# A change to a kernel

A Trainium2 kernel in raw Bass. Each change is traced through the code before it is run; then its result is given, and at the end why.

## The inputs

The reference program's inputs, by name, type and shape:

~~~text
x: float32 [64, 64, 1024]
itok_B_78_3631: int32 [64]
itok_B_0_7: int32 [64]
itok_B_2182_4065: int32 [64]
_lenS: int32 [64]
L0_cond_log_dt: float32 [64]
L0_cond_C: float32 [64, 64, 2]
L0_cond_log_A_real: float32 [64, 64]
L0_cond_A_imag: float32 [64, 64]
L0_cond_D: float32 [64]
L1_cond_W_sess: float32 [8, 64, 128]
L1_cond_b_sess: float32 [8, 128]
L1_cond_W2: float32 [128, 64]
L1_cond_b2: float32 [64]
~~~

## The kernel

This version passes the check below. Parts that the changes do not touch are left out, as marked.

~~~python
import math
from contextlib import ExitStack
import concourse.bass as bass
from concourse import mybir
F32 = mybir.dt.float32
F32R = mybir.dt.float32r
I32 = mybir.dt.int32
F16 = mybir.dt.float16
ALU = mybir.AluOpType
ACT = mybir.ActivationFunctionType
B, C, T = 64, 64, 1024
N = 64
HID, SESS = 128, 8
P = 128
HALF = T // 2
CH = T // P
DUOS = CH // 2
SPLIT = CH - 3
RAD = 32
KPAD = T + P
QUAD = 4
ROUNDS = C // QUAD
AHEAD = 2
GROUP = 8
BODIES = C // GROUP
PAIRS = C // 2
PG = GROUP // 2
STEPS = 2 * PAIRS
LEAD = 3
MAGIC = 1.5 * 2.0 ** 23
TURN = 6.283185
INV_TURN = 1.0 / (2.0 * math.pi)
LN2_HI = 0.693359375
LN2_LO = math.log(2.0) - LN2_HI
def need(eng, sem, value):
    if isinstance(value, int) and value <= 0:
        return
    eng.wait_ge(sem, value)
def build_program(nc, x, len1, sid, len2, chans, log_dt, cc, log_a, a_imag, dskip, w_sess, b_sess, w2, b2, out):
    kr = nc.dram_tensor("kr", (C, KPAD), F32, kind="Internal").ap()
    xcd = nc.dram_tensor("xcd", (B, C, T), F32, kind="Internal").ap()
    wsd = nc.dram_tensor("wsd", (SESS, C, 2, HID), F32, kind="Internal").ap()
    xc_rows = xcd.rearrange("b c t -> (b c) t")
    out_rows = out.rearrange("b c t -> (b c) t")
    toeplitz = bass.AP(kr.tensor, 0, [[KPAD, C], [1, P], [1, T]])
    def chunk_rows(rows, q, h, g):
        view = bass.AP(rows.tensor, 0, [[2 * T, PAIRS], [T, 2], [P, 2], [C * T, B], [2 * P, DUOS], [1, P]])
        return view[bass.ds(q, 1), h, g ^ h].rearrange("q b m t -> (q b) m t")
    ctx = ExitStack()
    with ctx:
        def sb(name, shape, dt=F32):
            return ctx.enter_context(nc.sbuf_tensor(name, shape, dt))
        def sem(name):
            return ctx.enter_context(nc.semaphore(name))
        ident = sb("ident", [P, P])
# ... lines 56 to 83 left out
        exps_i = sb("exps_i", [P, 2, RAD], I32)
        exps = sb("exps", [P, 2, RAD])
        par = sb("par", [P, 4, C])
        phase = sb("phase", [P, 4])
        mag = sb("mag", [P, 2, C, RAD])
        turns = sb("turns", [P, 2, QUAD, RAD])
        nearest = sb("nearest", [P, 3, QUAD, RAD])
        wave = sb("wave", [P, 3, QUAD, RAD])
# ... lines 92 to 95 left out
        xin = sb("xin", [P, PG, 2, DUOS, P])
# ... lines 97 to 101 left out
        xf = sb("xf", [P, 2, 2, CH * B])
        yst = sb("yst", [P, 2, 2, DUOS, P])
        xc = sb("xc", [P, PG, T])
# ... lines 105 to 114 left out
        ps_t = ctx.enter_context(nc.psum_tensor("ps_t", [P, 2, 512], F32))
        ps_y = ctx.enter_context(nc.psum_tensor("ps_y", [P, 4, 512], F32))
        ps_k = ctx.enter_context(nc.psum_tensor("ps_k", [P, 2, 512], F32))
# ... lines 118 to 126 left out
        in_d = sem("in_d")
        ident_done = sem("ident_done")
        iota_done = sem("iota_done")
        d_zero = sem("d_zero")
        chain = sem("chain")
        abs_done = sem("abs_done")
        red_half = sem("red_half")
        sin_half = sem("sin_half")
        stack_done = sem("stack_done")
        par_t = sem("par_t")
        par_done = sem("par_done")
        mag_arg = sem("mag_arg")
        mag_done = sem("mag_done")
        maker = sem("maker")
        wave_arg = sem("wave_arg")
        wave_done = sem("wave_done")
        sum_done = sem("sum_done")
        e_done = sem("e_done")
# ... lines 145 to 152 left out
        x_loaded = [sem(f"x_loaded{n}") for n in range(PG)]
        w_loaded = [sem(f"w_loaded{n}") for n in range(PG)]
        w_first = sem("w_first")
        first_rows = [sem(f"first_rows{n}") for n in range(PG - 1)]
        xt_done = sem("xt_done")
        xh_done = sem("xh_done")
        xl_done = sem("xl_done")
        wh_done = sem("wh_done")
        wl_done = sem("wl_done")
        conv_done = sem("conv_done")
        y_done = sem("y_done")
        x_added = sem("x_added")
        y_stored = [sem(f"y_stored{n}") for n in range(2)]
        xc_loaded = [sem(f"xc_loaded{n}") for n in range(PG)]
        wb_loaded = [sem(f"wb_loaded{n}") for n in range(PG)]
        wb_zero = sem("wb_zero")
# ... lines 169 to 178 left out
        tmask_done = sem("tmask_done")
        z_done = sem("z_done")
        out_done = sem("out_done")
        stored = [sem(f"stored{n}") for n in range(2)]
        block = ctx.enter_context(nc.Block())
        def bodies_of(eng, body):
            body(0)
            with eng.Fori(1, BODIES - 1) as i:
                body(i)
            body(BODIES - 1)
        def steps_of(eng, step):
            for k in range(GROUP - LEAD, GROUP):
                step(-1, k)
            for k in range(GROUP):
                step(0, k)
            with eng.Fori(1, BODIES - 1) as i:
                for k in range(GROUP):
                    step(i, k)
            for k in range(GROUP):
                step(BODIES - 1, k)
        def makes(i):
            return not isinstance(i, int) or i < BODIES - 1
        def pair_exists(i, k):
            return not isinstance(i, int) or PG * i + k < PAIRS
        def exists(i, k):
            return not isinstance(i, int) or 0 <= GROUP * i + k < STEPS
        @block.sync
        def _(sp):
            sp.dma_start(ld[:], log_dt.rearrange("(h a) -> h a", a=1)).then_inc(in_ld, 16)
            sp.dma_start(la[:], log_a).then_inc(in_la, 16)
            def load_w(i, k):
                if k % 2 == 0:
                    sp.wait_ge(k_stored, i * 32 + (16 * (k // 2) + 16))
                src = toeplitz[bass.ds(i * GROUP + 2 * k, 2)].rearrange("h s c -> s h c")
                sp.dma_start(wf[:, 2 * (k % PG):2 * (k % PG) + 2, :], src).then_inc(w_loaded[k % PG], 16)
            def store_kernels(j):
                sp.wait_ge(krow_done, j + 1)
                sp.dma_start(kr[bass.ds(j * QUAD, QUAD), 0:T].rearrange("h (a b) -> h a b", b=RAD),
                             krow[:]).then_inc(k_stored, 16)
            def store_y(i, k):
                for h in range(2):
                    sp.wait_ge(x_added, i * GROUP + (2 * k + h + 1))
                    for g in range(2):
                        sp.dma_start(chunk_rows(xcd, i * PG + k, h, g), yst[g * B:(g + 1) * B, k % 2, h]
                                     ).then_inc(y_stored[k % 2], 16)
            def load_weights(i, k):
                for b in range(2):
                    s = sp.value_load(sids[0:1, bass.ds(i * GROUP + (2 * k + b), 1)], min_val=0, max_val=SESS - 1)
                    sp.dma_start(wb[b * C:(b + 1) * C, k % PG, b, :, :].bitcast(F32),
                                 wsd[bass.ds(s, 1)].rearrange("s c v n -> (s c) v n")).then_inc(wb_loaded[k % PG], 16)
            def load_first_x(k):
                for h in range(2):
                    for g in range(2):
                        sp.dma_start(xin[g * B:(g + 1) * B, k, h], chunk_rows(x, k, h, g)).then_inc(x_loaded[k], 16)
            load_first_x(0)
            sp.wait_ge(d_zero, 1)
            for q in range(QUAD):
                sp.dma_start(dplace[RAD * (q + 1) - 1:RAD * (q + 1), :, RAD - 1:RAD],
                             bass.AP(dskip.tensor, q, [[C, 1], [QUAD, ROUNDS], [1, 1]]),
                             allow_slow_non_contiguous=True).then_inc(in_d, 16)
            sp.dma_start(kr[:, T:KPAD], zrow[:]).then_inc(k_pad, 16)
            sp.dma_start(len1_i[:], bass.AP(len1.tensor, 0, [[0, 2], [1, B], [1, 1]])).then_inc(in_len1, 16)
            load_first_x(1)
            for n, v in enumerate((len2, chans, sid)):
                sp.dma_start(ints[:, n, :], bass.AP(v.tensor, 0, [[0, P], [1, B]])).then_inc(in_ints, 16)
            sp.dma_start(sids[:], sid.rearrange("(a b) -> a b", a=1)).then_inc(in_sids, 16)
            sp.dma_start(bs[:], b_sess).then_inc(in_late, 16)
            sp.dma_start(w2_s[:], w2).then_inc(in_late, 16)
            sp.dma_start(b2_col[:], bass.AP(b2.tensor, 0, [[0, 2], [1, C], [1, 1]])).then_inc(in_late, 16)
            sp.wait_ge(k_pad, 16)
            store_kernels(0)
# ... lines 250 to 255 left out
            def body1(i):
                for k in range(PG):
                    if isinstance(i, int) and i == 0 and k == PG - 1:
                        sp.wait_ge(ws_done, 1)
                        for v in range(2):
                            sp.dma_start(wsd[:, :, v, :].rearrange("s c n -> c s n"), ws_parts[:, :, v, :].bitcast(F32)
                                         ).then_inc(ws_stored, 16)
                        sp.wait_ge(in_sids, 16)
                    if isinstance(i, int) and i == BODIES - 1 and k == PG - 2:
                        sp.wait_ge(ws_stored, 32)
                        for n in range(PG):
                            load_weights(0, n)
                    if pair_exists(i, k + 2):
                        load_w(i, k + 2)
                    if not (isinstance(i, int) and (i == 0 and k == 0 or i == BODIES - 1 and k == PG - 1)):
                        store_y(i - (k == 0), (k - 1) % PG)
                    if k % 2 == 1 and makes(i):
                        store_kernels(i * 2 + (k // 2 + AHEAD))
            bodies_of(sp, body1)
            store_y(BODIES - 1, PG - 2)
            def load_rows(k, b, rows, done):
                sp.dma_start(xc[b * C + rows.start:b * C + rows.stop, k, :],
                             xc_rows[(2 * k + b) * C + rows.start:(2 * k + b) * C + rows.stop, :]).then_inc(done, 16)
            sp.wait_ge(y_stored[0], 64 * (PAIRS // 2))
            sp.wait_ge(y_stored[1], 64 * (PAIRS // 2 - 1))
            for k in range(PG - 1):
                for b in range(2):
                    load_rows(k, b, slice(0, C - 2), first_rows[k])
            store_y(BODIES - 1, PG - 1)
            def load_pair(i, k):
                need(sp, out_done, i * GROUP + (2 * (k - PG) + 2))
                sp.dma_start(xc[:, k % PG, :], xc_rows[bass.ds(i * (PG * P) + k * P, P), :]
                             ).then_inc(xc_loaded[k % PG], 16)
            def store_pair(i, k):
                sp.wait_ge(out_done, i * GROUP + (2 * k + 2))
                sp.dma_start(out_rows[bass.ds(i * (PG * P) + k * P, P), :], z[:, k % 2, :]
                             ).then_inc(stored[k % 2], 16)
            sp.wait_ge(y_stored[1], 64 * (PAIRS // 2))
            for k in range(PG - 1):
                load_rows(k, 0, slice(C - 2, C), first_rows[k])
                load_rows(k, 1, slice(C - 2, C), xc_loaded[k])
            load_pair(0, PG - 1)
            def body2(i):
                for k in range(PG):
                    if pair_exists(i, k + PG):
                        load_pair(i, k + PG)
                    if pair_exists(i, k + 1):
                        store_pair(i, k)
                    if pair_exists(i, k + PG):
                        load_weights(i, k + PG)
            bodies_of(sp, body2)
            for n in range(2):
                sp.wait_ge(out_done, STEPS - 1 + n)
                half = slice(n * HALF, (n + 1) * HALF)
                sp.dma_start(out_rows[(PAIRS - 1) * P:PAIRS * P, half], z[:, 1, half]).then_inc(stored[1 - n], 16)
            sp.wait_ge(stored[0], 16 * (PAIRS // 2 + 1))
            sp.wait_ge(stored[1], 16 * (PAIRS // 2))
        @block.gpsimd
        def _(pool):
            nc.gpsimd.memset(dplace[:], 0.0)
            nc.gpsimd.memset(zrow[:], 0.0).then_inc(d_zero, 1)
            nc.gpsimd.memset(ones[:], 1.0).then_inc(ident_done, 1)
            pool.wait_ge(ident_done, 1)
            nc.gpsimd.affine_select(out=ident[:], in_=ones[:], compare_op=ALU.is_equal, fill=0.0, base=0,
                                    pattern=[[-1, P]], channel_multiplier=1).then_inc(ident_done, 1)
            nc.gpsimd.iota(exps_i[:, 0, :], pattern=[[-1, RAD]], base=RAD - 1, channel_multiplier=0).then_inc(iota_done, 1)
            nc.gpsimd.iota(exps_i[:, 1, :], pattern=[[-RAD, RAD]], base=RAD * (RAD - 1),
                           channel_multiplier=0).then_inc(iota_done, 1)
            nc.gpsimd.iota(duo_i[:], pattern=[[2 * P, DUOS], [1, P]], base=0, channel_multiplier=0).then_inc(iota_done, 1)
            nc.gpsimd.iota(row_i, pattern=[[1, T]], base=0, channel_multiplier=0).then_inc(iota_done, 1)
            for n in range(2):
                pool.wait_ge(iota_done, 4 + n)
                nc.gpsimd.iota(chan_i[n * C:(n + 1) * C, :], pattern=[[0, 1]], base=0,
                               channel_multiplier=1).then_inc(iota_done, 1)
            pool.wait_ge(iota_done, 6)
            nc.gpsimd.iota(sess_i[:], pattern=[[0, 1]], base=0, channel_multiplier=1).then_inc(iota_done, 1)
            pool.wait_ge(par_done, 1)
            for own in (slice(0, AHEAD * QUAD), slice(AHEAD * QUAD, C)):
                count = own.stop - own.start
                nc.gpsimd.tensor_tensor(
                    mag[:, :, own, :], par[:, 1, own].unsqueeze(1).unsqueeze(3).to_broadcast([P, 2, count, RAD]),
                    exps[:].unsqueeze(2).to_broadcast([P, 2, count, RAD]), ALU.mult).then_inc(mag_arg, 1)
            pool.wait_ge(mag_arg, 2)
            for b in range(2):
                nc.gpsimd.memset(wb[(1 - b) * C:(2 - b) * C, :, b, :, :].bitcast(F32), 0.0).then_inc(wb_zero, 1)
                pool.wait_ge(wb_zero, b + 1)
            def body1(i):
                for k in range(GROUP):
                    pool.wait_ge(y_done, i * GROUP + (k + 1))
                    own = yst[:, (k // 2) % 2, k % 2]
                    nc.gpsimd.tensor_tensor(own, own, xin[:, k // 2, k % 2], ALU.add
                                            ).then_inc(x_added, 1)
            bodies_of(pool, body1)
            def body2(i):
                for k in range(GROUP):
                    pool.wait_ge(z_done, i * GROUP + (k + 1))
                    half = slice((k % 2) * HALF, (k % 2 + 1) * HALF)
                    nc.gpsimd.tensor_tensor(z[:, (k // 2) % 2, half], z[:, (k // 2) % 2, half],
                                            xc[:, k // 2, half], ALU.add).then_inc(out_done, 1)
            bodies_of(pool, body2)
        @block.scalar
        def _(act):
            def load_x(i, k):
                need(act, x_added, i * GROUP + 2 * (k - PG + 1))
                for h in range(2):
                    for g in range(2):
                        act.dma_start(xin[g * B:(g + 1) * B, k % PG, h], chunk_rows(x, i * PG + k, h, g)
                                     ).then_inc(x_loaded[k % PG], 16)
            act.dma_start(ai[:], a_imag).then_inc(in_ai, 16)
            act.dma_start(ccs[:], cc).then_inc(in_ai, 16)
            act.wait_ge(in_la, 16)
# ... lines 367 to 370 left out
            def waves(j):
                act.wait_ge(wave_arg, j * 2 + 1)
                nc.scalar.activation(wave[:, 0:2], wave[:, 0:2], ACT.Sin, scale=-TURN, bias=phase[:, 2:3]
                                     ).then_inc(wave_done, 1)
                act.wait_ge(wave_arg, j * 2 + 2)
                nc.scalar.activation(wave[:, 2], wave[:, 2], ACT.Sin, scale=-TURN, bias=phase[:, 3:4]
                                     ).then_inc(wave_done, 1)
            def decays(n):
                own = slice(0, AHEAD * QUAD) if n == 0 else slice(AHEAD * QUAD, C)
                act.wait_ge(mag_arg, n + 1)
                nc.scalar.activation(mag[:, :, own, :], mag[:, :, own, :], ACT.Exp).then_inc(mag_done, 1)
            def split_x(i, k):
                act.wait_ge(xt_done, i * PG + (k + 1))
                need(act, conv_done, i * GROUP + (2 * k - 2))
                nc.scalar.copy(xf[:, k % 2], ps_t[:])
                nc.scalar.copy(xh[:, k % 2], ps_t[:]).then_inc(xh_done, 1)
            waves(0)
            decays(0)
            split_x(0, 0)
            waves(1)
            def split_w(i, k):
                if isinstance(i, int) and i == 0 and k == 0:
                    act.wait_ge(w_first, 16)
                else:
                    act.wait_ge(w_loaded[(k // 2) % PG], i * 16 + (16 * (k // GROUP) + 16))
                need(act, conv_done, i * GROUP + (k // 2 * 2 - 2))
                nc.scalar.copy(wh[:, k % 4, P:], wf[:, k % GROUP, P:]).then_inc(wh_done, 1)
            for h in range(2):
                split_w(0, h)
            decays(1)
            def body1(i):
                for k in range(PG):
                    if pair_exists(i, k + 2):
                        load_x(i, k + 2)
                    if pair_exists(i, k + 1):
                        split_x(i, k + 1)
                        if k % 2 == 0 and makes(i):
                            waves(i * 2 + (k // 2 + AHEAD))
                        for h in range(2):
                            split_w(i, 2 * (k + 1) + h)
            bodies_of(act, body1)
            def step(i, k):
                if exists(i, k + 1):
                    n = (k + 1) % 2
                    act.wait_ge(mm1_done, i * GROUP + (k + 2))
                    need(act, mm2_done, i * GROUP + k)
                    for b in range(2):
                        nc.scalar.activation(hid[:, n, b, :], ps_h[:, n, b, :], ACT.Gelu,
                                             bias=cols_p[:, ((k + 1) // 2) % PG, b:b + 1]).then_inc(hid_done, 1)
                if exists(i, k + LEAD):
                    kk = k + LEAD
                    if isinstance(i, int) and i <= 0 and kk % 2 == 0 and GROUP * i + kk < GROUP - 2:
                        act.wait_ge(first_rows[kk // 2 % PG], 48)
                    if kk % 2 == 0:
                        act.wait_ge(xc_loaded[(kk // 2) % PG], i * 16 + (16 * (kk // GROUP) + 16))
                    act.wait_ge(cols_done, i * PG + (kk // 2 + 1))
                    need(act, mm1_done, i * GROUP + (kk - 3))
                    half = slice((kk % 2) * HALF, (kk % 2 + 1) * HALF)
                    nc.scalar.activation(xch[:, kk % 4, :], xc[:, (kk // 2) % PG, half], ACT.Copy,
                                         scale=cols_p[:, (kk // 2) % PG, 2:3]).then_inc(xch_done, 1)
            steps_of(act, step)
        @block.vector
        def _(dve):
            steps = [0]
            def link(ins):
                steps[0] += 1
                ins.then_inc(chain, 1)
                dve.wait_ge(chain, steps[0])
            for n, v in enumerate((0.25, 0.0)):
                part = slice(n * N, (n + 1) * N)
# ... lines 441 to 445 left out
            s = [small[:, n, :] for n in range(18)]
            c_re, c_im = ccs[:, :, 0], ccs[:, :, 1]
            TT, TS, STT = nc.vector.tensor_tensor, nc.vector.tensor_scalar, nc.vector.scalar_tensor_tensor
            whole, rem, poly = tiny[:, 0:1], tiny[:, 1:2], tiny[:, 2:3]
            dve.wait_ge(in_ld, 16)
            link(TS(whole, ld[:], 1.0 / math.log(2.0), MAGIC, ALU.mult, ALU.add))
            link(TS(whole, whole, -MAGIC, -126.0, ALU.add, ALU.max))
# ... lines 453 to 467 left out
            STT(s[3], s[2], 0.5, s[8], ALU.mult, ALU.subtract)
            TT(s[4], s[10], s[9], ALU.subtract).then_inc(red_half, 1)
            for n in range(2):
                part = slice(n * N, (n + 1) * N)
                nc.vector.tensor_copy(stack[:, 0, part], s[2])
                nc.vector.tensor_copy(stack[:, 1, part], s[1]).then_inc(stack_done, 1)
            TT(s[11], s[0], s[0], ALU.mult)
            link(TT(s[12], ai[:], ai[:], ALU.mult))
            link(TT(s[11], s[11], s[12], ALU.add))
            link(nc.vector.reciprocal(s[11], s[11]))
            MAKER = 5
            def angles(j):
                own = par[:, 0, bass.ds(j * QUAD, QUAD)]
                need(dve, e_done, j * 1)
                TT(turns[:], own.unsqueeze(1).unsqueeze(3).to_broadcast([P, 2, QUAD, RAD]),
                   exps[:].unsqueeze(2).to_broadcast([P, 2, QUAD, RAD]), ALU.mult).then_inc(maker, 1)
                dve.wait_ge(maker, j * MAKER + 1)
                TS(nearest[:, 0:2], turns[:], phase[:, 0:1], MAGIC, ALU.add, ALU.add).then_inc(maker, 1)
                TS(nearest[:, 2], turns[:, 1], phase[:, 1:2], MAGIC, ALU.add, ALU.add).then_inc(maker, 1)
                dve.wait_ge(maker, j * MAKER + 2)
                STT(wave[:, 0:2], nearest[:, 0:2], MAGIC, turns[:], ALU.subtract, ALU.subtract).then_inc(wave_arg, 1)
                dve.wait_ge(maker, j * MAKER + 3)
                STT(wave[:, 2], nearest[:, 2], MAGIC, turns[:, 1], ALU.subtract, ALU.subtract).then_inc(wave_arg, 1)
            dve.wait_ge(iota_done, 7)
            link(nc.vector.tensor_copy(exps[:], exps_i[:]))
            dve.wait_ge(par_t, 1)
            nc.vector.tensor_copy(par[:, 0:2], ps_k[:, 1, 0:2 * C].rearrange("p (q h) -> p q h", q=2)
                                  ).then_inc(par_done, 1)
            dve.wait_ge(par_done, 1)
            angles(0)
            dve.wait_ge(sin_half, 2)
            link(TS(s[12], s[5], -1.0, 1.0, ALU.mult, ALU.add))
            link(nc.vector.reciprocal(s[12], s[12]))
# ... lines 501 to 510 left out
            link(TT(s[17], c_im, s[12], ALU.mult))
            TT(s[13], s[13], s[14], ALU.subtract)
            link(TT(s[15], s[15], s[17], ALU.add))
            TT(s[12], s[13], s[0], ALU.mult)
            TT(s[14], s[15], ai[:], ALU.mult)
            TT(s[16], s[13], ai[:], ALU.mult)
            link(TT(s[17], s[15], s[0], ALU.mult))
            TT(s[14], s[14], s[12], ALU.subtract)
            link(TT(s[16], s[16], s[17], ALU.add))
            for n in range(2):
                part = slice(n * N, (n + 1) * N)
                sign = 1.0 - 2.0 * n
                STT(stack[:, 2, part], s[14], 2.0 * sign, s[11], ALU.mult, ALU.mult)
                STT(stack[:, 3, part], s[16], -2.0 * sign, s[11], ALU.mult, ALU.mult).then_inc(stack_done, 1)
            dve.wait_ge(par_t, 2)
            nc.vector.tensor_copy(par[:, 2:4], ps_k[:, 1, 2 * C:4 * C].rearrange("p (q h) -> p q h", q=2)
                                  ).then_inc(par_done, 1)
            dve.wait_ge(par_done, 2)
            def factors(j):
                hs = bass.ds(j * QUAD, QUAD)
                dve.wait_ge(wave_done, j * 2 + 2)
                need(dve, k_done, j * 1)
                for n in (1, 2):
                    TT(wave[:, n], wave[:, n], par[:, n + 1, hs].unsqueeze(2).to_broadcast([P, QUAD, RAD]), ALU.mult
                       ).then_inc(maker, 1)
                TT(e1[:], wave[:, 0], mag[:, 0, hs, :], ALU.mult)
                dve.wait_ge(maker, j * MAKER + 5)
                TT(wave[:, 1], wave[:, 1], wave[:, 2], ALU.add).then_inc(sum_done, 1)
                dve.wait_ge(sum_done, j + 1)
                TT(e2[:], wave[:, 1], mag[:, 1, hs, :], ALU.mult).then_inc(e_done, 1)
            def finish_kernels(j):
                dve.wait_ge(k_done, j + 1)
                need(dve, k_stored, j * 16)
                TT(krow[:], ps_k[:, 0, 0:RAD], dplace[:, bass.ds(j, 1), :].rearrange("p j b -> p (j b)"), ALU.add
                   ).then_inc(krow_done, 1)
            def split_x(i, k):
                dve.wait_ge(xh_done, i * PG + (k + 1))
                nc.vector.tensor_tensor(xl[:, k % 2], ps_t[:], xh[:, k % 2], ALU.subtract).then_inc(xl_done, 1)
            dve.wait_ge(mag_done, 1)
            factors(0)
            dve.wait_ge(in_d, 64)
            finish_kernels(0)
            angles(1)
            split_x(0, 0)
            factors(1)
            finish_kernels(1)
            dve.wait_ge(in_len1, 16)
            nc.vector.tensor_copy(duo_t[:], duo_i[:])
            for n in range(2):
                for g in range(2):
                    TS(limit[g * B:(g + 1) * B, n:n + 1], len1_i[g * B:(g + 1) * B, :], -float(P * (g != n)), None,
                       ALU.add).then_inc(limit_done, 1)
            def tables():
                dve.wait_ge(in_ints, 48)
                nc.vector.tensor_copy(row_t[:], row_i)
                nc.vector.tensor_copy(chan_of[:], chan_i[:])
                nc.vector.tensor_copy(sess_of[:], sess_i[:])
                link(nc.vector.tensor_copy(ints_f[:], ints[:]))
                TS(onehot[:], ints_f[0:SESS, 2, :], sess_of[:], None, ALU.is_equal).then_inc(onehot_done, 1)
                for n in range(2):
                    part = slice(n * C, (n + 1) * C)
                    own = ints_f[part].rearrange("p v (q b) -> p v q b", b=2)
                    nc.vector.tensor_copy(cols[part, :, 3], own[:, 0, :, n])
                    last = TS(cols[part, :, 2], own[:, 1, :, n], chan_of[part, :], None, ALU.is_gt)
                link(last)
            def split_w(i, k):
                dve.wait_ge(wh_done, i * GROUP + (k + 1))
                nc.vector.tensor_tensor(wl[:, k % 4, P:], wf[:, k % GROUP, P:], wh[:, k % 4, P:],
                                        ALU.subtract).then_inc(wl_done, 1)
            def keep_y(i, k):
                need(dve, y_stored[(k // 2) % 2], i * 128 + 64 * (k // 4))
                nc.vector.scalar_tensor_tensor(
                    yst[:, (k // 2) % 2, k % 2].rearrange("p m t -> p (m t)"), duo_t[:].rearrange("p m t -> p (m t)"),
                    limit[:, k % 2:k % 2 + 1], ps_y[:, k % 4, ::-1],
                    ALU.is_lt, ALU.mult).then_inc(y_done, 1)
            def keep_pair(i, k):
                for h in range(2):
                    dve.wait_ge(conv_done, i * GROUP + (2 * k + h + 1))
                    keep_y(i, 2 * k + h)
# ... lines 590 to 592 left out
            def body1(i):
                for k in range(PG):
                    j = i * 2 + (k // 2 + AHEAD)
                    if k % 2 == 0 and makes(i):
                        angles(j)
                    if pair_exists(i, k + 1):
                        split_x(i, k + 1)
                        split_w(i, 2 * (k + 1))
                    if k % 2 == 0 and makes(i):
                        if isinstance(i, int) and i == 0 and k == 0:
                            dve.wait_ge(mag_done, 2)
                        factors(j)
                    if k % 2 == 1 and makes(i):
                        finish_kernels(j)
                    if pair_exists(i, k + 1):
                        split_w(i, 2 * (k + 1) + 1)
                    keep_pair(i, k)
                    if isinstance(i, int) and i == 0 and k == 0:
                        tables()
                    if isinstance(i, int) and i == 0 and k == 2:
                        dve.wait_ge(bias_mm, 1)
                        nc.vector.tensor_copy(cols[:, :, 0:2], ps_k[:, 1, 0:B].rearrange("p (q b) -> p q b", b=2)
                                              ).then_inc(tables_done, 1)
                        dve.wait_ge(in_ws, 16)
                        nc.vector.tensor_copy(ws_parts[:, :, 0, :], ws).then_inc(ws_upper, 1)
                        dve.wait_ge(ws_upper, 1)
                        nc.vector.tensor_tensor(ws_parts[:, :, 1, :], ws, ws_parts[:, :, 0, :], ALU.subtract
                                                ).then_inc(ws_done, 1)
            bodies_of(dve, body1)
            def pair_columns(i, k):
                nc.vector.tensor_copy(cols_p[:, k % PG, :], cols[:, bass.ds(i * PG + k, 1), :].rearrange("p q v -> p (q v)")
                                      ).then_inc(cols_done, 1)
            def step(i, k):
# ... lines 626 to 650 left out
            pair_columns(0, 0)
            dve.wait_ge(cols_done, 1)
            steps_of(dve, step)
        @block.tensor
        def _(pe):
            def transpose_x(i, k):
                need(pe, xl_done, i * PG + k)
                pe.wait_ge(x_loaded[k % PG], i * 64 + (64 * (k // PG) + 64))
                for h in range(2):
                    for m in range(DUOS):
                        to = m if h == 0 else DUOS - 1 - m
                        last = nc.tensor.transpose(ps_t[:, h, to * P:(to + 1) * P], xin[:, k % PG, h, m, :], ident[:])
                last.then_inc(xt_done, 1)
            def kernels(j):
                pe.wait_ge(e_done, j + 1)
                need(pe, krow_done, j * 1)
                for q in range(QUAD):
                    last = nc.tensor.matmul(ps_k[RAD * q:RAD * (q + 1), 0, 0:RAD], e2[:, q, :], e1[:, q, :],
                                            start=True, stop=True)
                last.then_inc(k_done, 1)
            pe.wait_ge(ident_done, 2)
            transpose_x(0, 0)
            for n in range(2):
                pe.wait_ge(stack_done, 2 * n + 2)
                if n == 1:
                    pe.wait_ge(par_done, 1)
                for q in (2 * n, 2 * n + 1):
                    last = nc.tensor.transpose(ps_k[:, 1, q * C:(q + 1) * C], stack[:, q, :], ident[0:C, 0:C])
                last.then_inc(par_t, 1)
            kernels(0)
            kernels(1)
            def conv(i, k):
                xs = k % 2
                pe.wait_ge(xl_done, i * PG + (k + 1))
                need(pe, y_done, i * GROUP + (2 * k - 2))
                def lags(w, n, c, duos):
                    own = w[:, n, :].rearrange("p (m v t) -> p m v t", v=2, t=P)
                    return own[:, (c + 1) // 2:(c + 1) // 2 + duos, (c + 1) % 2, :]
                def duo_product(h, c):
                    duos = (CH - c) // 2
                    dst = ps_y[:, 2 * (k % 2) + h, 0:duos * P].rearrange("p (m t) -> p m t", t=P)
                    cols = slice(c * B, (c + 2) * B) if h == 0 else slice((CH - 2 - c) * B, (CH - c) * B)
                    if c >= SPLIT:
                        return nc.tensor.matmul(dst, xf[:, xs, h, cols], lags(wf, 2 * k + h, c, duos),
                                                start=False, stop=(c == CH - 2))
                    for t, (w, v) in enumerate(((wh, xh), (wl, xh), (wh, xl))):
                        last = nc.tensor.matmul(dst, v[:, xs, h, cols], lags(w, (2 * k + h) % 4, c, duos),
                                                start=(c == 0 and t == 0), stop=False)
                    return last
                for h in range(2):
                    pe.wait_ge(wl_done, i * GROUP + (2 * k + h + 1))
                    duo_product(h, 0)
                for h in range(2):
                    first = slice(0, B) if h == 0 else slice((CH - 1) * B, CH * B)
                    nc.tensor.matmul(
                        ps_y[(1 - h) * B:(2 - h) * B, 2 * (k % 2) + h, :].rearrange("p (m t) -> p m t", t=P),
                        xf[:, xs, h, first], lags(wf, 2 * k + h, -1, DUOS), start=False, stop=False)
                for h in range(2):
                    for c in range(1, CH - 1):
                        last = duo_product(h, c)
                    last.then_inc(conv_done, 1)
            def body1(i):
                for k in range(PG):
                    if pair_exists(i, k + 1):
                        transpose_x(i, k + 1)
                    conv(i, k)
                    if k % 2 == 0 and makes(i):
                        kernels(i * 2 + (k // 2 + AHEAD))
                    if isinstance(i, int) and i == 0 and k == 1:
                        pe.wait_ge(onehot_done, 1)
                        pe.wait_ge(in_late, 48)
                        nc.tensor.matmul(ps_k[:, 1, 0:B], bs[:], onehot[:], start=True, stop=True).then_inc(bias_mm, 1)
            bodies_of(pe, body1)
            pe.wait_ge(xl_done, PAIRS)
            pe.wait_ge(y_done, C)
            pe.wait_ge(wb_zero, 2)
            def step(i, k):
                if exists(i, k):
                    hf = k % 2
                    pe.wait_ge(hid_done, i * (2 * GROUP) + (2 * k + 2))
                    need(pe, z_done, i * GROUP + (k - 1))
                    for b in range(2):
                        last = nc.tensor.matmul(ps_o[b * C:(b + 1) * C, hf, :], w2_s[:], hid[:, hf, b, :],
                                                start=True, stop=True)
                    last.then_inc(mm2_done, 1)
                if exists(i, k + 2):
                    kk = k + 2
                    hf, m, xs = kk % 2, (kk // 2) % PG, kk % 4
                    pe.wait_ge(xcl_done, i * GROUP + (kk + 1))
                    if hf == 0:
                        pe.wait_ge(wb_loaded[m], i * 32 + (32 * (kk // GROUP) + 32))
                    need(pe, hid_done, i * (2 * GROUP) + (2 * kk - 2))
                    for b in range(2):
                        for t, (part, v) in enumerate(((0, xch), (0, xcl), (1, xch))):
                            last = nc.tensor.matmul(ps_h[:, hf, b, :], wb[:, m, b, part, :], v[:, xs, :],
                                                    start=(t == 0), stop=(t == 2))
                    last.then_inc(mm1_done, 1)
            steps_of(pe, step)
_INS = ["x", "itok_B_78_3631", "itok_B_0_7", "itok_B_2182_4065", "_lenS", "L0_cond_log_dt", "L0_cond_C",
        "L0_cond_log_A_real", "L0_cond_A_imag", "L0_cond_D", "L1_cond_W_sess", "L1_cond_b_sess", "L1_cond_W2",
        "L1_cond_b2"]
def kernel(**inputs):
# ... lines 753 to 757 left out
    for name in _INS:
        a = np.ascontiguousarray(inputs[name])
        arrays[f"in_{name}"] = a
        args.append(nc.dram_tensor(f"in_{name}", a.shape, mybir.dt.from_np(a.dtype), kind="ExternalInput").ap())
    args.append(nc.dram_tensor("out_0", (B, C, T), F32, kind="ExternalOutput").ap())
# ... lines 763 to 767 left out
~~~

## The check

Each version is built for the chip and then run in the instruction-level simulator with its race detector on. The run must end, and the outputs must be finite and agree with the reference within bounds. A version can fail by a data race, a semaphore race, a deadlock, NaN or inf, wrong values, a read of memory that it has not written, or a refusal by the build. The simulator fills memory that was never written with NaN and refuses most reads of bytes that still belong to an earlier tile.

## Change 1, to the kernel above

~~~diff
--- before.py
+++ after.py
@@ -127,6 +127,7 @@
         in_d = sem("in_d")
         ident_done = sem("ident_done")
         iota_done = sem("iota_done")
+        exps_done = sem("exps_done")
         d_zero = sem("d_zero")
         chain = sem("chain")
         abs_done = sem("abs_done")
@@ -153,7 +154,9 @@
         x_loaded = [sem(f"x_loaded{n}") for n in range(PG)]
         w_loaded = [sem(f"w_loaded{n}") for n in range(PG)]
         w_first = sem("w_first")
-        first_rows = [sem(f"first_rows{n}") for n in range(PG - 1)]
+        first_rows = sem("first_rows")
+        next_rows = sem("next_rows")
+        late_rows = sem("late_rows")
         xt_done = sem("xt_done")
         xh_done = sem("xh_done")
         xl_done = sem("xl_done")
@@ -162,6 +165,8 @@
         conv_done = sem("conv_done")
         y_done = sem("y_done")
         x_added = sem("x_added")
+        last_added = sem("last_added")
+        y_last = sem("y_last")
         y_stored = [sem(f"y_stored{n}") for n in range(2)]
         xc_loaded = [sem(f"xc_loaded{n}") for n in range(PG)]
         wb_loaded = [sem(f"wb_loaded{n}") for n in range(PG)]
@@ -179,6 +184,7 @@
         tmask_done = sem("tmask_done")
         z_done = sem("z_done")
         out_done = sem("out_done")
+        last_out = sem("last_out")
         stored = [sem(f"stored{n}") for n in range(2)]
         block = ctx.enter_context(nc.Block())
         def bodies_of(eng, body):
@@ -202,6 +208,16 @@
             return not isinstance(i, int) or PG * i + k < PAIRS
         def exists(i, k):
             return not isinstance(i, int) or 0 <= GROUP * i + k < STEPS
+        MAKER = 5
+        def angles(eng, own_engine, j):
+            TT, TS = own_engine.tensor_tensor, own_engine.tensor_scalar
+            own = par[:, 0, bass.ds(j * QUAD, QUAD)]
+            need(eng, e_done, j * 1)
+            TT(turns[:], own.unsqueeze(1).unsqueeze(3).to_broadcast([P, 2, QUAD, RAD]),
+               exps[:].unsqueeze(2).to_broadcast([P, 2, QUAD, RAD]), ALU.mult).then_inc(maker, 1)
+            eng.wait_ge(maker, j * MAKER + 1)
+            TS(nearest[:, 0:2], turns[:], phase[:, 0:1], MAGIC, ALU.add, ALU.add).then_inc(maker, 1)
+            TS(nearest[:, 2], turns[:, 1], phase[:, 1:2], MAGIC, ALU.add, ALU.add).then_inc(maker, 1)
         @block.sync
         def _(sp):
             sp.dma_start(ld[:], log_dt.rearrange("(h a) -> h a", a=1)).then_inc(in_ld, 16)
@@ -215,12 +231,18 @@
                 sp.wait_ge(krow_done, j + 1)
                 sp.dma_start(kr[bass.ds(j * QUAD, QUAD), 0:T].rearrange("h (a b) -> h a b", b=RAD),
                              krow[:]).then_inc(k_stored, 16)
+            def store_channel(i, k, h):
+                last = isinstance(i, int) and i == BODIES - 1 and k == PG - 1
+                if last and h == 1:
+                    sp.wait_ge(last_added, 1)
+                else:
+                    sp.wait_ge(x_added, i * GROUP + (2 * k + h + 1))
+                for g in range(2):
+                    sp.dma_start(chunk_rows(xcd, i * PG + k, h, g), yst[g * B:(g + 1) * B, k % 2, h]
+                                 ).then_inc(y_last if last else y_stored[k % 2], 16)
             def store_y(i, k):
                 for h in range(2):
-                    sp.wait_ge(x_added, i * GROUP + (2 * k + h + 1))
-                    for g in range(2):
-                        sp.dma_start(chunk_rows(xcd, i * PG + k, h, g), yst[g * B:(g + 1) * B, k % 2, h]
-                                     ).then_inc(y_stored[k % 2], 16)
+                    store_channel(i, k, h)
             def load_weights(i, k):
                 for b in range(2):
                     s = sp.value_load(sids[0:1, bass.ds(i * GROUP + (2 * k + b), 1)], min_val=0, max_val=SESS - 1)
@@ -239,6 +261,7 @@
             sp.dma_start(kr[:, T:KPAD], zrow[:]).then_inc(k_pad, 16)
             sp.dma_start(len1_i[:], bass.AP(len1.tensor, 0, [[0, 2], [1, B], [1, 1]])).then_inc(in_len1, 16)
             load_first_x(1)
+            load_first_x(2)
             for n, v in enumerate((len2, chans, sid)):
                 sp.dma_start(ints[:, n, :], bass.AP(v.tensor, 0, [[0, P], [1, B]])).then_inc(in_ints, 16)
             sp.dma_start(sids[:], sid.rearrange("(a b) -> a b", a=1)).then_inc(in_sids, 16)
@@ -273,15 +296,21 @@
                         store_kernels(i * 2 + (k // 2 + AHEAD))
             bodies_of(sp, body1)
             store_y(BODIES - 1, PG - 2)
-            def load_rows(k, b, rows, done):
-                sp.dma_start(xc[b * C + rows.start:b * C + rows.stop, k, :],
-                             xc_rows[(2 * k + b) * C + rows.start:(2 * k + b) * C + rows.stop, :]).then_inc(done, 16)
+            xc_pairs = xc_rows.rearrange("(q b c) t -> b c q t", b=2, c=C)
+            def load_rows(b, channels, pairs, done):
+                sp.dma_start(xc[b * C + channels.start:b * C + channels.stop, pairs, :], xc_pairs[b, channels, pairs, :]
+                             ).then_inc(done, 16)
+            last_two = slice(C - 2, C)
+            store_y(BODIES - 1, PG - 1)
             sp.wait_ge(y_stored[0], 64 * (PAIRS // 2))
             sp.wait_ge(y_stored[1], 64 * (PAIRS // 2 - 1))
-            for k in range(PG - 1):
-                for b in range(2):
-                    load_rows(k, b, slice(0, C - 2), first_rows[k])
-            store_y(BODIES - 1, PG - 1)
+            for b in range(2):
+                load_rows(b, slice(0, C - 2), slice(0, 1), first_rows)
+            sp.wait_ge(y_last, 64)
+            for b in range(2):
+                load_rows(b, last_two, slice(0, PG - 1), late_rows)
+            for b in range(2):
+                load_rows(b, slice(0, C - 2), slice(1, PG - 1), next_rows)
             def load_pair(i, k):
                 need(sp, out_done, i * GROUP + (2 * (k - PG) + 2))
                 sp.dma_start(xc[:, k % PG, :], xc_rows[bass.ds(i * (PG * P) + k * P, P), :]
@@ -290,10 +319,6 @@
                 sp.wait_ge(out_done, i * GROUP + (2 * k + 2))
                 sp.dma_start(out_rows[bass.ds(i * (PG * P) + k * P, P), :], z[:, k % 2, :]
                              ).then_inc(stored[k % 2], 16)
-            sp.wait_ge(y_stored[1], 64 * (PAIRS // 2))
-            for k in range(PG - 1):
-                load_rows(k, 0, slice(C - 2, C), first_rows[k])
-                load_rows(k, 1, slice(C - 2, C), xc_loaded[k])
             load_pair(0, PG - 1)
             def body2(i):
                 for k in range(PG):
@@ -305,7 +330,7 @@
                         load_weights(i, k + PG)
             bodies_of(sp, body2)
             for n in range(2):
-                sp.wait_ge(out_done, STEPS - 1 + n)
+                sp.wait_ge(out_done if n == 0 else last_out, STEPS - 1 if n == 0 else 1)
                 half = slice(n * HALF, (n + 1) * HALF)
                 sp.dma_start(out_rows[(PAIRS - 1) * P:PAIRS * P, half], z[:, 1, half]).then_inc(stored[1 - n], 16)
             sp.wait_ge(stored[0], 16 * (PAIRS // 2 + 1))
@@ -329,7 +354,12 @@
                                channel_multiplier=1).then_inc(iota_done, 1)
             pool.wait_ge(iota_done, 6)
             nc.gpsimd.iota(sess_i[:], pattern=[[0, 1]], base=0, channel_multiplier=1).then_inc(iota_done, 1)
+            pool.wait_ge(iota_done, 2)
+            nc.gpsimd.tensor_copy(exps[:], exps_i[:]).then_inc(exps_done, 1)
+            pool.wait_ge(exps_done, 1)
             pool.wait_ge(par_done, 1)
+            pool.wait_ge(chain, 1)
+            angles(pool, nc.gpsimd, 0)
             for own in (slice(0, AHEAD * QUAD), slice(AHEAD * QUAD, C)):
                 count = own.stop - own.start
                 nc.gpsimd.tensor_tensor(
@@ -341,6 +371,8 @@
                 pool.wait_ge(wb_zero, b + 1)
             def body1(i):
                 for k in range(GROUP):
+                    if isinstance(i, int) and i == BODIES - 1 and k == GROUP - 1:
+                        break
                     pool.wait_ge(y_done, i * GROUP + (k + 1))
                     own = yst[:, (k // 2) % 2, k % 2]
                     nc.gpsimd.tensor_tensor(own, own, xin[:, k // 2, k % 2], ALU.add
@@ -348,6 +380,8 @@
             bodies_of(pool, body1)
             def body2(i):
                 for k in range(GROUP):
+                    if isinstance(i, int) and i == BODIES - 1 and k == GROUP - 1:
+                        break
                     pool.wait_ge(z_done, i * GROUP + (k + 1))
                     half = slice((k % 2) * HALF, (k % 2 + 1) * HALF)
                     nc.gpsimd.tensor_tensor(z[:, (k // 2) % 2, half], z[:, (k // 2) % 2, half],
@@ -384,6 +418,8 @@
                 need(act, conv_done, i * GROUP + (2 * k - 2))
                 nc.scalar.copy(xf[:, k % 2], ps_t[:])
                 nc.scalar.copy(xh[:, k % 2], ps_t[:]).then_inc(xh_done, 1)
+            act.wait_ge(par_t, 1)
+            nc.scalar.copy(par[:, 0:2], ps_k[:, 1, 0:2 * C].rearrange("p (q h) -> p q h", q=2)).then_inc(par_done, 1)
             waves(0)
             decays(0)
             split_x(0, 0)
@@ -400,14 +436,14 @@
             decays(1)
             def body1(i):
                 for k in range(PG):
-                    if pair_exists(i, k + 2):
+                    if pair_exists(i, k + 2) and not (isinstance(i, int) and i == 0 and k == 0):
                         load_x(i, k + 2)
                     if pair_exists(i, k + 1):
-                        split_x(i, k + 1)
                         if k % 2 == 0 and makes(i):
                             waves(i * 2 + (k // 2 + AHEAD))
-                        for h in range(2):
-                            split_w(i, 2 * (k + 1) + h)
+                        split_x(i, k + 1)
+                        split_w(i, 2 * (k + 1))
+                        split_w(i, 2 * (k + 1) + 1)
             bodies_of(act, body1)
             def step(i, k):
                 if exists(i, k + 1):
@@ -419,10 +455,12 @@
                                              bias=cols_p[:, ((k + 1) // 2) % PG, b:b + 1]).then_inc(hid_done, 1)
                 if exists(i, k + LEAD):
                     kk = k + LEAD
-                    if isinstance(i, int) and i <= 0 and kk % 2 == 0 and GROUP * i + kk < GROUP - 2:
-                        act.wait_ge(first_rows[kk // 2 % PG], 48)
-                    if kk % 2 == 0:
-                        act.wait_ge(xc_loaded[(kk // 2) % PG], i * 16 + (16 * (kk // GROUP) + 16))
+                    if kk % 2 == 0 and isinstance(i, int) and GROUP * i + kk < GROUP - 2:
+                        act.wait_ge(first_rows if GROUP * i + kk == 0 else next_rows, 32)
+                        act.wait_ge(late_rows, 32)
+                    elif kk % 2 == 0:
+                        uncounted = 16 * ((kk // 2) % PG < PG - 1)
+                        act.wait_ge(xc_loaded[(kk // 2) % PG], i * 16 + (16 * (kk // GROUP) + 16 - uncounted))
                     act.wait_ge(cols_done, i * PG + (kk // 2 + 1))
                     need(act, mm1_done, i * GROUP + (kk - 3))
                     half = slice((kk % 2) * HALF, (kk % 2 + 1) * HALF)
@@ -446,6 +484,11 @@
             s = [small[:, n, :] for n in range(18)]
             c_re, c_im = ccs[:, :, 0], ccs[:, :, 1]
             TT, TS, STT = nc.vector.tensor_tensor, nc.vector.tensor_scalar, nc.vector.scalar_tensor_tensor
+            def reduce(j):
+                dve.wait_ge(maker, j * MAKER + 2)
+                STT(wave[:, 0:2], nearest[:, 0:2], MAGIC, turns[:], ALU.subtract, ALU.subtract).then_inc(wave_arg, 1)
+                dve.wait_ge(maker, j * MAKER + 3)
+                STT(wave[:, 2], nearest[:, 2], MAGIC, turns[:, 1], ALU.subtract, ALU.subtract).then_inc(wave_arg, 1)
             whole, rem, poly = tiny[:, 0:1], tiny[:, 1:2], tiny[:, 2:3]
             dve.wait_ge(in_ld, 16)
             link(TS(whole, ld[:], 1.0 / math.log(2.0), MAGIC, ALU.mult, ALU.add))
@@ -475,26 +518,6 @@
             link(TT(s[12], ai[:], ai[:], ALU.mult))
             link(TT(s[11], s[11], s[12], ALU.add))
             link(nc.vector.reciprocal(s[11], s[11]))
-            MAKER = 5
-            def angles(j):
-                own = par[:, 0, bass.ds(j * QUAD, QUAD)]
-                need(dve, e_done, j * 1)
-                TT(turns[:], own.unsqueeze(1).unsqueeze(3).to_broadcast([P, 2, QUAD, RAD]),
-                   exps[:].unsqueeze(2).to_broadcast([P, 2, QUAD, RAD]), ALU.mult).then_inc(maker, 1)
-                dve.wait_ge(maker, j * MAKER + 1)
-                TS(nearest[:, 0:2], turns[:], phase[:, 0:1], MAGIC, ALU.add, ALU.add).then_inc(maker, 1)
-                TS(nearest[:, 2], turns[:, 1], phase[:, 1:2], MAGIC, ALU.add, ALU.add).then_inc(maker, 1)
-                dve.wait_ge(maker, j * MAKER + 2)
-                STT(wave[:, 0:2], nearest[:, 0:2], MAGIC, turns[:], ALU.subtract, ALU.subtract).then_inc(wave_arg, 1)
-                dve.wait_ge(maker, j * MAKER + 3)
-                STT(wave[:, 2], nearest[:, 2], MAGIC, turns[:, 1], ALU.subtract, ALU.subtract).then_inc(wave_arg, 1)
-            dve.wait_ge(iota_done, 7)
-            link(nc.vector.tensor_copy(exps[:], exps_i[:]))
-            dve.wait_ge(par_t, 1)
-            nc.vector.tensor_copy(par[:, 0:2], ps_k[:, 1, 0:2 * C].rearrange("p (q h) -> p q h", q=2)
-                                  ).then_inc(par_done, 1)
-            dve.wait_ge(par_done, 1)
-            angles(0)
             dve.wait_ge(sin_half, 2)
             link(TS(s[12], s[5], -1.0, 1.0, ALU.mult, ALU.add))
             link(nc.vector.reciprocal(s[12], s[12]))
@@ -511,6 +534,7 @@
             link(TT(s[17], c_im, s[12], ALU.mult))
             TT(s[13], s[13], s[14], ALU.subtract)
             link(TT(s[15], s[15], s[17], ALU.add))
+            reduce(0)
             TT(s[12], s[13], s[0], ALU.mult)
             TT(s[14], s[15], ai[:], ALU.mult)
             TT(s[16], s[13], ai[:], ALU.mult)
@@ -550,7 +574,9 @@
             factors(0)
             dve.wait_ge(in_d, 64)
             finish_kernels(0)
-            angles(1)
+            dve.wait_ge(exps_done, 1)
+            angles(dve, nc.vector, 1)
+            reduce(1)
             split_x(0, 0)
             factors(1)
             finish_kernels(1)
@@ -594,9 +620,11 @@
                 for k in range(PG):
                     j = i * 2 + (k // 2 + AHEAD)
                     if k % 2 == 0 and makes(i):
-                        angles(j)
+                        angles(dve, nc.vector, j)
+                        reduce(j)
                     if pair_exists(i, k + 1):
                         split_x(i, k + 1)
+                    if pair_exists(i, k + 1):
                         split_w(i, 2 * (k + 1))
                     if k % 2 == 0 and makes(i):
                         if isinstance(i, int) and i == 0 and k == 0:
@@ -619,6 +647,8 @@
                         nc.vector.tensor_tensor(ws_parts[:, :, 1, :], ws, ws_parts[:, :, 0, :], ALU.subtract
                                                 ).then_inc(ws_done, 1)
             bodies_of(dve, body1)
+            dve.wait_ge(y_done, C)
+            TT(yst[:, 1, 1], yst[:, 1, 1], xin[:, PG - 1, 1], ALU.add).then_inc(last_added, 1)
             def pair_columns(i, k):
                 nc.vector.tensor_copy(cols_p[:, k % PG, :], cols[:, bass.ds(i * PG + k, 1), :].rearrange("p q v -> p (q v)")
                                       ).then_inc(cols_done, 1)
@@ -651,6 +681,8 @@
             pair_columns(0, 0)
             dve.wait_ge(cols_done, 1)
             steps_of(dve, step)
+            dve.wait_ge(z_done, STEPS)
+            TT(z[:, 1, HALF:], z[:, 1, HALF:], xc[:, PG - 1, HALF:], ALU.add).then_inc(last_out, 1)
         @block.tensor
         def _(pe):
             def transpose_x(i, k):
@@ -679,6 +711,9 @@
                 last.then_inc(par_t, 1)
             kernels(0)
             kernels(1)
+            pe.wait_ge(xl_done, 1)
+            for _ in range(5):
+                nc.tensor.matmul(ps_y[:, 3, :], ident[:], xf[:, 0, 0, :], start=True, stop=True)
             def conv(i, k):
                 xs = k % 2
                 pe.wait_ge(xl_done, i * PG + (k + 1))
@@ -713,14 +748,16 @@
                 for k in range(PG):
                     if pair_exists(i, k + 1):
                         transpose_x(i, k + 1)
+                    if k % 2 == 1 and makes(i):
+                        kernels(i * 2 + (k // 2 + AHEAD))
                     conv(i, k)
-                    if k % 2 == 0 and makes(i):
-                        kernels(i * 2 + (k // 2 + AHEAD))
                     if isinstance(i, int) and i == 0 and k == 1:
                         pe.wait_ge(onehot_done, 1)
                         pe.wait_ge(in_late, 48)
                         nc.tensor.matmul(ps_k[:, 1, 0:B], bs[:], onehot[:], start=True, stop=True).then_inc(bias_mm, 1)
             bodies_of(pe, body1)
+            for _ in range(8):
+                nc.tensor.matmul(ps_k[:, 0, :], ident[:], xf[:, 0, 0, :], start=True, stop=True)
             pe.wait_ge(xl_done, PAIRS)
             pe.wait_ge(y_done, C)
             pe.wait_ge(wb_zero, 2)
~~~

### Trace

**1. Inventory, in diff order.**
- New semaphores: `exps_done`, `first_rows`/`next_rows`/`late_rows` (replacing a list), `last_added`, `y_last`, `last_out`.
- `angles` becomes shared by engines. Its last two STTs become `reduce` on Vector.
- SP: `store_channel` replaces the body of `store_y`. `load_first_x(2)` is added. The row loads are regrouped, and the final wait changes.
- Pool: builds `exps`, runs `angles(0)`, and skips the last add of each phase.
- ACT: copies `par[:, 0:2]`, skips `load_x(0, 2)`, runs `waves` before `split_x`, and has new `xc` waits.
- DVE: loses `iota_done >= 7`, the `exps` copy, the `par` copy and `angles(0)`. It gains `reduce(0)` and two final adds.
- PE: 5 dummy matmuls into `ps_y` bank 3, 8 into `ps_k` bank 0, and `kernels` moved from even k after conv to odd k before conv.

**2. Setup chain.** Does `par[:, 0:2]` still reach every reader? ACT waits `par_t >= 1`, copies and increments `par_done` to 1. Pool waits `par_done >= 1`. PE waits the same before its n == 1 transposes into `ps_k` bank 1, so ACT's read and PE's write of that bank are separated. `par_t` 2 follows, and only then does DVE make `par_done` 2, so the two increments are ordered. DVE's `angles(1)` reads `par[:, 0]` after `par_done >= 2`. Ordered.

**3. `maker` with two producers.** Pool makes 1, 2, 3. `reduce(0)` waits 2, then 3. `factors(0)` waits `wave_done >= 2`, which follows `wave_arg` 2 and so maker 3, then adds 4 and 5. `angles(1)` adds 6, waits 6, then adds 7 and 8, and `reduce(1)` waits 7 and 8. Each threshold has one possible producer. DVE's later writes of `turns` and `nearest` follow Pool's reads because DVE has waited for maker 3.

**4. `exps` and the removed iota wait.** `exps_i` is complete at `iota_done >= 6`; the later wait for 2 adds nothing. Pool copies, waits `exps_done >= 1`, then uses `exps`. DVE waits `exps_done` before `angles(1)`. `tables()` also reads `sess_i`, the seventh iota. It precedes the `exps` copy on Pool; the Trainium skill says each Q7 is FIFO and an instruction completes only when all eight cores are done, so `exps_done` covers it, as well as `duo_i`, `row_i` and `chan_i`.

**5. `phase` on Pool.** `pool.wait_ge(chain, 1)` stands for DVE's fills of `phase`. The fills are among left-out lines (kernel, 441 to 445). The first printed link, `link(TS(whole, ...))`, comes after them, and the Vector queue is strict FIFO. Whether an earlier link is hidden there cannot be read.

**6. Can setup deadlock?** ACT's `waves(0)` needs `reduce(0)`. DVE needs `sin_half` 2 before it, which ACT issues in lines before the copy (partly left out). Pool's `angles(0)` needs only ACT's copy and chain 1. `stack_done` 2, which lets PE raise `par_t`, precedes DVE's `sin_half` wait. No cycle in the printed lines.

**7. `kernels` moved.** Trip i=0:
- DVE k=0: `angles(2)`, `reduce(2)`, split_x(1), split_w(2), `factors(2)` (e_done 3), split_w(3), keep_pair(0).
- PE k=0: transpose(1), conv(0). PE k=1: transpose(2) needs xl_done 2, kernels(2) needs e_done 3 and krow_done 2, then conv(1).
- DVE k=1: split_x(2), split_w(4), finish_kernels(2) needs k_done 3. PE reaches kernels(2) without DVE k=1.

Is split_w(4) blocked? It needs load_w(0, 2), `k_stored >= 32`, so kernels 0 and 1 only. At k=3 split_w(8) needs load_w(0, 4), `k_stored >= 48`. store_kernels(2) was issued at SP k=1 after krow_done 3. Kernels(3) on PE k=3 needs e_done 4 (DVE k=2) and krow_done 3. At i=6 the rounds are 14 and 15. Body 7 makes none. The cycle does not arise.

**8. ACT order.** `waves(j)` at even k now precedes split_x(k+1). DVE runs `angles(j)`, `reduce(j)` before its own split_x(k+1), so it does not need ACT's split first. For i=1, k=0 DVE gets there after keep_pair(0, 3), whose splits were done at k=2. It proceeds.

**9. `load_first_x(2)`.** `xin[:, 2]` receives 64 on `x_loaded[2]`. The skipped call is exactly load_x(0, 2), which had no positive `x_added` wait. load_x(1, 2) waits `x_added >= 6`, behind PE's use of the first 64, so 128 is reached in order.

**10. First dummy matmuls.** They read `xf[:, 0, 0, :]`, 512 fp32 columns, written by ACT before `xh_done`, and `xl_done >= 1` covers that. Output fills one bank, `ps_y[:, 3]`, before conv(0, 1) writes there with `start=True` over 512 columns and 128 partitions. Split_x(0, 2) rewrites `xf` slot 0 only after `conv_done >= 2`, later in PE's in-order matmuls.

**11. Second dummy matmuls.** Does DVE still read `ps_k` bank 0? The last reader is finish_kernels(15) at i=6, k=3. Before split_w(6, 9), it precedes the `wl_done` that conv(7, 0) needs. So PE is past it. `xf` slot 0 was last written by split_x(7, 2), awaited by conv(7, 2). A view over `xf` used by phase 2 would be exposed, but buffer lines are left out (kernel, 92 to 114). Nothing printed shows one.

**12. Last y add.** Pool makes `x_added` 63 in all. SP waits 56+7=63 for h=0, then `last_added`. DVE adds `xin[:, 3, 1]` into `yst[:, 1, 1]` after `y_done >= 64`: slots (7//2)%2=1, 7%2=1 match. `y_last` receives 4*16=64. `y_stored[1]` ends at 15*64=960, equal to SP's wait and to keep_y's final 7*128+64=960. Largest ACT need on `x_added` is 56.

**13. Row loads.** View `(q b c) t -> b c q t` gives row (2q+b)*64+c, as before. Channels 0 to 61 need heads through pair 30, which the two y_stored waits give; channels 62, 63 follow `y_last >= 64`. Each of the three semaphores gets exactly 32. Slots 0..2 are complete under first+late (pair 0) and next+late (pairs 1, 2).

ACT: i=-1, kk=8 is global 0 and uses first_rows; kk=10 is global 2; i=0, kk=4 is global 4. Global 6 waits `xc_loaded[3] >= 16`, from load_pair(0, 3). Pair 4 waits 16+16-16=16, its first counted load. At i=1: kk=4, pair 6, waits 16; kk=6, pair 7, waits 32; kk=8, pair 8, waits 32. All match counts. DVE's step (left out: kernel, 626 to 650) cannot be checked for another wait on these.

**14. Last output add.** Pool makes `out_done` 63. store_pair's maximum is 62, load_pair's 56, and the final n=0 wait is 63. DVE waits `z_done >= 64` and adds `z[:, 1, HALF:]` and `xc[:, 3, HALF:]`, the right slot and half. `last_out` 1 gates the store. `stored` totals are unchanged, 17*16 and 16*16.

**15. Legality.** Pool's operands are all SBUF. ACT and DVE read PSUM singly. Dummy matmuls are fp32 by fp32 into fp32, 512 columns each. No fault.

**16. Weighing.** Counts, slots and orders agree everywhere printed. The riskiest new access is the second dummy group's read of `xf` with its write of `ps_k` bank 0. The bank is closed by `pe.wait_ge(wl_done, ...)` in body 7; the read rests on `xf` having no phase-2 view. The forecast is a pass, with a data race as the residual.

Verdict before the run: it passes the check (chance of passing: 82 in 100).

### Result

The version passed the check.

## Why change 1 passed

A near version deadlocked:

~~~text
DeadlockException: Deadlock detected!
simulate(): machine quiescent with 29 timeline(s) still parked — deadlock:
  core 0 I-1049: parked on SemWait { wait: SyncWait { sync_type: semaphore, id: 122, ant_name: Some("wave_arg"), wait_mode: sem_ge_imm, wait_value: Some(5), wait_reg: None }, receive_overhead_ns: 8 }
  core 0 I-1701: parked on SemWait { wait: SyncWait { sync_type: semaphore, id: 149, ant_name: Some("wh_done"), wait_mode: sem_ge_imm, wait_value: Some(3), wait_reg: None }, receive_overhead_ns: 7 }
[cut]
~~~

From that version to this one:

~~~diff
--- before.py
+++ after.py
@@ -440,7 +440,7 @@
                         load_x(i, k + 2)
                     if pair_exists(i, k + 1):
-                        split_x(i, k + 1)
                         if k % 2 == 0 and makes(i):
                             waves(i * 2 + (k // 2 + AHEAD))
+                        split_x(i, k + 1)
                         split_w(i, 2 * (k + 1))
                         split_w(i, 2 * (k + 1) + 1)
@@ -620,4 +620,7 @@
                 for k in range(PG):
                     j = i * 2 + (k // 2 + AHEAD)
+                    if k % 2 == 0 and makes(i):
+                        angles(dve, nc.vector, j)
+                        reduce(j)
                     if pair_exists(i, k + 1):
                         split_x(i, k + 1)
@@ -625,17 +628,14 @@
                         split_w(i, 2 * (k + 1))
                     if k % 2 == 0 and makes(i):
-                        angles(dve, nc.vector, j)
-                        reduce(j)
+                        if isinstance(i, int) and i == 0 and k == 0:
+                            dve.wait_ge(mag_done, 2)
+                        factors(j)
+                    if k % 2 == 1 and makes(i):
+                        finish_kernels(j)
                     if pair_exists(i, k + 1):
                         split_w(i, 2 * (k + 1) + 1)
-                    if k % 2 == 1 and makes(i):
-                        finish_kernels(j)
                     keep_pair(i, k)
                     if isinstance(i, int) and i == 0 and k == 0:
                         tables()
-                    if k % 2 == 0 and makes(i):
-                        if isinstance(i, int) and i == 0 and k == 0:
-                            dve.wait_ge(mag_done, 2)
-                        factors(j)
                     if isinstance(i, int) and i == 0 and k == 2:
                         dve.wait_ge(bias_mm, 1)
~~~

The easiest place to break was the order inside `body1` on two in-order queues. ACT's `waves(2)` waits `wave_arg` for 2*2+1 = 5, and only DVE's `reduce(2)` raises it. ACT runs `waves(2)` before its `split_w(0, 2)`, the third `wh_done` increment.

The passing DVE code calls `angles(dve, nc.vector, j)` and `reduce(j)` before `split_x(i, k + 1)` and `split_w(i, 2 * (k + 1))`. The phases therefore need nothing that ACT does after its wait.

The near version put them after `split_w(i, 2 * (k + 1))`. In body 0, k = 0, DVE's `dve.wait_ge(wh_done, i * GROUP + (k + 1))` then asks for 3, while ACT stands before that copy. The message prints both waits, `wave_arg` 5 (I-1049) and `wh_done` 3 (I-1701). It does not name the engines, but the code gives each value one matching pair. The rest of the parked list is cut.

The other moves in that diff do not enter this cycle. With DVE's phases first, either ACT order of `waves` and `split_x` avoids it by the code (not run separately). The rule comes from the code: a wait must not precede, on its own queue, the increment that its producer needs first. The base kernel was protected by calling `angles(j)` before DVE's splits.

The trace in hindsight. Step 8 decided it: "DVE runs `angles(j)`, `reduce(j)` before its own split_x(k+1)", which also places them before `split_w`, the wait in the near version's message. Step 7 listed the same DVE order for k = 0. Step 16 ranked the second dummy matmul group as riskiest, whereas the near run shows that the phase order was a place that really breaks.

Step 5 rested on left-out lines for the `phase` fills, step 6 on left-out ACT lines, step 11 on unseen buffer views and step 13 on the left-out DVE `step`. The pass settles these doubts for the simulated run, and does not settle them for the chip.

To carry over. When work is reordered inside a loop body shared by in-order engines, list for each wait what its producer must pass first, and check that none of it comes later on the waiting engine's own queue. Here that means `wave_arg` against `wh_done` and `xh_done`.
